# A change to a kernel

A Trainium2 kernel in raw Bass. Each change is traced through the code before it is run; then its result is given, and at the end why.

## The inputs

The reference program's inputs, by name, type and shape:

~~~text
x: float32 [8, 512, 256]
cond_256: float32 [8, 64]
cond_64: float32 [8, 64]
L0_cond_input_basis: float32 [64, 256]
L0_cond_mode_to_rank: float32 [64, 64]
L0_cond_output_basis: float32 [64, 256]
L0_ffn_router_w: float32 [256, 8]
L0_ffn_w1: float32 [8, 256, 512]
L0_ffn_w2: float32 [8, 512, 256]
L1_cond_q_right: float32 [4, 64]
L1_cond_spectral_gate: float32 [1, 1, 1, 64]
L1_ffn_wqkv: float32 [2, 256, 1536]
L1_ffn_q_scale: float32 [2, 64]
L1_ffn_k_scale: float32 [2, 64]
L1_ffn_wo: float32 [2, 512, 256]
L1_ffn_ln_g: float32 [2, 256]
L1_ffn_ln_b: float32 [2, 256]
L1_ffn_w1: float32 [2, 256, 1364]
L1_ffn_b1: float32 [2, 1364]
L1_ffn_w2: float32 [2, 682, 256]
L1_ffn_b2: float32 [2, 256]
~~~

## The kernel

This version passes the check below. Parts that the changes do not touch are left out, as marked.

~~~python
from contextlib import ExitStack
import concourse.bass as bass
from concourse import mybir
from concourse.alu_op_type import AluOpType as ALU
import numpy as np
F32 = mybir.dt.float32
BF16 = mybir.dt.bfloat16
U32 = mybir.dt.uint32
ACT = mybir.ActivationFunctionType
AX = mybir.AxisListType
P = 128
B, T, D = 8, 512, 256
DC = D // P
NW = T // P
K = 64
# ... lines 16 to 25 left out
L = 2
# ... lines 27 to 29 left out
HID = D * 4 * 2 // 3
HJ = [min(P, HID - j * P) for j in range((HID + P - 1) // P)]
NJ = len(HJ)
# ... lines 33 to 59 left out
def ffn_steps(s, l):
# ... lines 61 to 64 left out
    out += [st("gate", j=j) for j in range(NJ)] + [st("gelu")]
    out += [st("value", j=j) for j in range(NJ)] + [st("down", c=c) for c in range(DC)]
# ... lines 67 to 131 left out
def build(nc, x, cond_256, cond_64, L0_cond_input_basis, L0_cond_mode_to_rank, L0_cond_output_basis,
          L0_ffn_router_w, L0_ffn_w1, L0_ffn_w2, L1_cond_q_right, L1_cond_spectral_gate,
          L1_ffn_wqkv, L1_ffn_q_scale, L1_ffn_k_scale, L1_ffn_wo, L1_ffn_ln_g, L1_ffn_ln_b,
          L1_ffn_w1, L1_ffn_b1, L1_ffn_w2, L1_ffn_b2, rotary, out):
# ... lines 136 to 146 left out
    with ExitStack() as whole:
# ... lines 148 to 151 left out
        sb, _, sem = scope(whole)
# ... lines 153 to 156 left out
        tabs = sb("tabs", [P, L, 4, NW, DH])
        rot = sb("rot", [P, DC, D])
        wqkv = sb("wqkv", [P, L, DC, 3 * INNER])
        wo = sb("wo", [P, L, IC, D])
        w1 = sb("w1", [P, L, DC, 2 * HID])
        w2 = sb("w2", [P, L, NJ, D])
        lng = sb("lng", [P, L, DC])
        b1 = sb("b1", [P, L, 2, NJ])
        b2 = sb("b2", [P, L, DC])
        consts = sb("consts", [P, 4])
        y_row = sb("y_row", [P, B, G], U32)
        layer_weights = sem("layer_weights")
        expert_w = sem("expert_w")
        small_b = sem("small_b")
# ... lines 171 to 177 left out
        with ExitStack() as st:
            sb, ps, sem = scope(st)
            rw = sb("rw", [P, DC, E])
            lnb = sb("lnb", [P, L, DC])
            b1raw = sb("b1raw", [P, L, 2, NJ])
# ... lines 183 to 211 left out
            sc = sb("sc", [P, L, 4, DH])
# ... lines 213 to 216 left out
            iota8 = sb("iota8", [P, E + 1])
            region = sb("region", [P, E + 1])
            limit = sb("limit", [P, T * B // P])
            offset = sb("offset", [P, TILES])
            earlier = sb("earlier", [P, P], BF16)
            ones = sb("ones", [P, P])
            ones_bf = sb("ones_bf", [P, P], BF16)
            zero = sb("zero", [P, XW])
            xin = [sb(f"xin{i}", [P, NW, D]) for i in range(2)]
            xT = sb("xTa", [P, DC, T])
            projT = sb("projT", [K, T])
            hidT = sb("hidT", [K, T])
            xo = [sb(f"xo{i}", [P, 2, NW, XW]) for i in range(2)]
            lg = sb("lg", [P, NW, E])
            m8 = sb("m8", [P, NW, 8])
            i8 = sb("i8", [P, NW, 8], U32)
            i8f = sb("i8f", [P, NW, 2])
            gap = sb("gap", [P, NW])
            eg = sb("eg", [P, NW])
            den = sb("den", [P, NW])
            hits = sb("hits", [P, B + 1, G, E], BF16)
            hit_sum = sb("hit_sum", [P, E])
            hits_before = sb("hits_before", [P, E], BF16)
            cand = sb("cand", [P, G, E])
            cand_all = sb("cand_all", [P, B * G, E])
            shifts = sb("shifts", [P, B * G])
            slot_now = sb("slot_now", [P, G])
            slot = sb("slot", [P, B + 1, G])
            idx = [sb(f"idx{i}", [P, G], U32) for i in range(2)]
            spare_idx = sb("spare_idx", [P, SPARE], U32)
            pad_start = sb("pad_start", [1, E], U32)
            count = sb("count", [P, E])
            over = sb("over", [P, E, T * B // P])
            tiles = sb("tiles", [P, E + 1])
            end = sb("end", [P, E + 1])
            begin = sb("begin", [P, E + 1])
            shift = sb("shift", [P, E + 1])
            tile_a = sb("tile_a", [1, TILES, E + 1])
            tile_b = sb("tile_b", [1, TILES, E + 1])
            tile_f = sb("tile_f", [1, TILES])
            xb = ps("xb", [P, NW, 512])
            tb = [ps(f"tb{i}", [P, 512]) for i in range(2)]
            pb = ps("pb", [P, 512])
# ... lines 260 to 265 stand in the diff
            v_prep = sem("v_prep")
            a_prep = sem("a_prep")
            x_in = [sem(f"x_in{i}") for i in range(2)]
            x_full = sem("x_full")
            x_copied = sem("x_copied")
            proj_full = sem("proj_full_r")
            projT_done = sem("projT_done")
            hid_full = sem("hid_full")
            hidT_done = sem("hidT_done")
            hits_ready = sem("hits_ready")
            rank_full = sem("rank_full")
            xo_full = sem("xo_full")
            xo_copied = sem("xo_copied")
            lg_taken = sem("lg_taken")
            slot_ready = sem("slot_ready")
            scattered = [sem(f"scattered{i}") for i in range(2)]
            passed = sem("passed")
            totals = sem("totals")
            pads_ready = sem("pads_ready")
            padded = sem("padded")
            lnb_full = sem("lnb_full")
            chain = sem("chain")
            exp_done = sem("exp_done_a")
            gap_done = sem("gap_done")
            N_SMALL = 24
            PREP_QN = 3 + 3 * K + 16
            with nc.Block() as block:
                @block.sync
                def _(sp):
                    n = [0]
                    def small_load(dst, src, eng=sp):
                        eng.dma_start(dst, src, allow_slow_non_contiguous=True).then_inc(small_in, 16)
                        n[0] += 1
                    sp.dma_start(raw[:, :], L0_cond_mode_to_rank).then_inc(basis_in, 16)
                    sp.dma_start(basis[:, :], L0_cond_input_basis).then_inc(basis_in, 16)
                    sp.dma_start(outb[:, 0:D], L0_cond_output_basis).then_inc(basis_in, 16)
                    for half in range(2):
                        small_load(c256[half * K:(half + 1) * K, :], cond_256.rearrange("b k -> k b"))
                        small_load(qr[half * K:(half + 1) * K, :], L1_cond_q_right.rearrange("q k -> k q"))
                        small_load(gate[half * K:(half + 1) * K, :],
                                   L1_cond_spectral_gate.rearrange("a b c k -> k (a b c)"))
                    small_load(c64[:, :], cond_64.rearrange("b k -> k b"))
                    small_load(rw[:, :, :], L0_ffn_router_w.rearrange("(c p) e -> p c e", p=P))
                    small_load(rtab[:, :, :, :], rotary.rearrange("k (w p) d -> p k w d", p=P))
                    for l in range(L):
                        for kind, src in ((0, L1_ffn_q_scale), (2, L1_ffn_k_scale)):
                            small_load(sc[:, l, kind, :], src[l].partition_broadcast(P))
                            small_load(sc[:, l, kind + 1, 0:DH // 2],
                                       src[l, DH // 2:DH].partition_broadcast(P))
                            small_load(sc[:, l, kind + 1, DH // 2:DH],
                                       src[l, 0:DH // 2].partition_broadcast(P))
                    small_load(lng[:, :, :], L1_ffn_ln_g.rearrange("l (c p) -> p l c", p=P))
                    small_load(lnb[:, :, :], L1_ffn_ln_b.rearrange("l (c p) -> p l c", p=P))
                    small_load(b2[:, :, :], L1_ffn_b2.rearrange("l (c p) -> p l c", p=P))
# ... lines 320 to 325 stand in the diff
                        sp.dma_start(w2m[:, e, :, :], L0_ffn_w2[e].rearrange("(c p) d -> p c d", p=P)
                                     ).then_inc(expert_w, 16)
                    for l in range(L):
# ... lines 329 to 336 stand in the diff
                                     ).then_inc(layer_weights, 16)
                        sp.dma_start(w2[0:HJ[-1], l, NJ - 1, :], L1_ffn_w2[l, full:HID]
                                     ).then_inc(layer_weights, 16)
                    with sp.Fori(0, B // 2 - 1) as i:
                        for par in range(2):
                            sp.wait_ge(x_full, i * 2 * DC + (par + 1) * DC)
                            sp.dma_start(xin[par][:, :, :], XROW[i * 2 + (par + 2)]).then_inc(x_in[par], 16)
                    sp.wait_ge(pads_ready, 1)
                    for e in range(E):
                        first_row = sp.value_load(pad_start[0:1, e:e + 1], min_val=0, max_val=SLOTS - P)
                        sp.dma_start(slots_x[bass.ds(first_row, P), :], zero[:, :]).then_inc(padded, 16)
                    sp.wait_ge(padded, 16 * E)
                @block.gpsimd
                def _(pool):
                    pool.memset(ident[:, :], 0.0).then_inc(made, 1)
                    pool.memset(ones[:, :], 1.0).then_inc(made, 1)
                    pool.memset(below[:, :], 0.0).then_inc(made, 1)
                    pool.memset(mask[:, :, :, :], 0.0).then_inc(made, 1)
                    pool.memset(earlier[:, :], 1.0).then_inc(made, 1)
                    pool.memset(ones_bf[:, :], 1.0).then_inc(made, 1)
                    pool.memset(zero[:, :], 0.0).then_inc(made, 1)
                    pool.iota(iota_i[:, :], [[1, E + 1]], base=0, channel_multiplier=0).then_inc(made, 1)
                    pool.iota(region_i[:, :], [[REGION, E + 1]], base=0, channel_multiplier=0).then_inc(made, 1)
                    pool.iota(lim_i[:, :], [[P, T * B // P]], base=0, channel_multiplier=0).then_inc(made, 1)
                    pool.iota(off_i[:, :], [[P, TILES]], base=0, channel_multiplier=0).then_inc(made, 1)
                    pool.iota(spare_idx[:, :], [[P, SPARE]], base=E * REGION, channel_multiplier=1).then_inc(made, 1)
                    pool.wait_ge(made, 12)
                    pool.affine_select(out=earlier[:, :], in_=earlier[:, :], compare_op=ALU.is_gt, fill=0.0,
                                       base=0, pattern=[[1, P]], channel_multiplier=-1).then_inc(made, 1)
                    pool.affine_select(out=ident[:, :], in_=ident[:, :], compare_op=ALU.not_equal, fill=1.0,
                                       base=0, pattern=[[-1, P]], channel_multiplier=1).then_inc(made, 1)
                    pool.affine_select(out=below[:, :], in_=below[:, :], compare_op=ALU.is_ge, fill=-1.0,
                                       base=0, pattern=[[1, K]], channel_multiplier=-1).then_inc(made, 1)
                    for par in range(2):
                        cur = mask[:, par, :, par * P:(par + 1) * P]
                        prev = mask[:, par, :, (1 - par) * P:(2 - par) * P]
                        pool.affine_select(out=cur, in_=cur, compare_op=ALU.is_ge, fill=MASKED, base=0,
                                           pattern=[[0, 2], [-1, P]], channel_multiplier=1).then_inc(made, 1)
                        pool.affine_select(out=prev, in_=prev, compare_op=ALU.is_ge, fill=MASKED, base=0,
                                           pattern=[[0, 2], [1, P]], channel_multiplier=-1).then_inc(made, 1)
                    def scatter(n, par):
                        pool.wait_ge(slot_ready, n + 2)
                        pool.wait_ge(xo_copied, n + 2)
                        pool.wait_ge(passed, n + 1)
                        pool.tensor_tensor(pace[:, 8:9], pace[:, 6:7], pace[:, 7:8], ALU.add).then_inc(passed, 1)
                        for k in range(2):
                            for w in range(NW):
                                g = k * NW + w
                                pool.indirect_dma_start(
                                    out=slots_x, out_offset=bass.IndirectOffsetOnAxis(ap=idx[par][:, g:g + 1], axis=0),
                                    in_=xo[par][:, k, w, :], in_offset=None).then_inc(scattered[par], 16)
                    for n in range(SPARE):
                        pool.indirect_dma_start(
                            out=slots_x, out_offset=bass.IndirectOffsetOnAxis(ap=spare_idx[:, n:n + 1], axis=0),
                            in_=zero[:, :], in_offset=None).then_inc(scattered[n % 2], 16)
                    pool.wait_ge(v_prep, 3)
                    with pool.Fori(0, B // 2) as i:
                        for par in range(2):
                            scatter(i * 2 + par, par)
                    for s in scattered:
                        pool.wait_ge(s, 16 * G * (B // 2) + 16 * SPARE // 2)
                @block.tensor
                def _(pe):
                    pe.wait_ge(basis_in, 16 * 3)
                    pe.wait_ge(made, N_MADE)
                    n = [0]
                    def done(mm):
                        n[0] += 1
                        mm.then_inc(pe_prep, 1)
                    done(pe.matmul(rk[0:K, 0:K], raw[:, :], raw[:, :], start=True, stop=True))
                    done(pe.transpose(pb[0:K, 0:K], raw[:, :], ident[0:K, 0:K]))
                    for c in range(DC):
                        pe.transpose(tb[0][:, c * K:(c + 1) * K], outb[:, c * P:(c + 1) * P], ident[0:K, 0:K])
                    for c in range(DC):
# ... lines 411 to 420 stand in the diff
                    pe.wait_ge(v_prep, base + 1)
                    pe.matmul(pb[0:K, 0:K], rawT[:, :], UT[:, :], start=True, stop=True).then_inc(pe_prep, 1)
                    pe.wait_ge(v_prep, base + 3)
                    pe.matmul(rk[0:K, 0:1], prod[:, :], ones[0:K, 0:1], start=True, stop=True).then_inc(pe_prep, 1)
                    pe.wait_ge(small_in, 16 * N_SMALL)
                    for c in range(DC):
                        mm = pe.matmul(pb[0:K, 0:E], outbT[:, c, :], rw[:, c, :], start=(c == 0), stop=(c == DC - 1))
                    mm.then_inc(pe_prep, 1)
                    def turn_x(par, n):
                        pe.wait_ge(x_in[par], n * 16 + 16)
                        for c in range(DC):
                            for w in range(NW):
                                mm = pe.transpose(tb[c][:, w * P:(w + 1) * P], xin[par][:, w, c * P:(c + 1) * P],
                                                  ident[:, :])
                            mm.then_inc(x_full, 1)
                    def rank(b):
                        out_ = rk[:, 0:G * E].rearrange("p (g e) -> p g e", g=G)
                        mine = hits[:, bass.ds(b, 1), :, :].rearrange("p o g e -> p (o g) e")
                        pe.wait_ge(hits_ready, b + 1)
                        pe.matmul(out_, earlier[:, :], mine, start=True, stop=False)
                        pe.matmul(out_, ones_bf[:, :], hits_before[:, :].unsqueeze(1).to_broadcast([P, G, E]),
                                  start=False, stop=False)
                        for d in range(1, G):
                            mm = pe.matmul(out_[:, d:G, :], ones_bf[:, :],
                                           hits[:, bass.ds(b, 1), 0:G - d, :].rearrange("p o g e -> p (o g) e"),
                                           start=False, stop=(d == G - 1))
                        mm.then_inc(rank_full, 1)
                    def sequence(i, par, last):
                        b = i * 2 + par
                        pe.wait_ge(x_copied, b * DC + DC)
                        for c in range(DC):
                            mm = pe.matmul(pb[0:K, :], basisT[:, c, :], xT[:, c, :], start=(c == 0), stop=(c == DC - 1))
                        mm.then_inc(proj_full, 1)
                        if not last:
                            turn_x(1 - par, i + par)
                        pe.wait_ge(projT_done, b + 1)
                        pe.matmul(pb[:, :], mtr[:, :], projT[:, :], start=True, stop=True).then_inc(hid_full, 1)
                        rank(b)
                        pe.wait_ge(hidT_done, b + 1)
                        pe.wait_ge(xo_copied, b + 1)
                        for w in range(NW):
                            mm = pe.matmul(xb[:, w, 0:D + E], hidT[:, w * P:(w + 1) * P], outb[:, :],
                                           start=True, stop=True)
                        mm.then_inc(xo_full, 1)
                    pe.wait_ge(v_prep, base + 11)
                    turn_x(0, 0)
                    with pe.Fori(0, B // 2 - 1) as i:
                        for par in range(2):
                            sequence(i, par, False)
                    sequence(B // 2 - 1, 0, False)
                    sequence(B // 2 - 1, 1, True)
                    rank(B)
# ... lines 473 to 488 stand in the diff
                    def step(ins):
                        n[0] += 1
                        ins.then_inc(v_prep, 1)
                        v.wait_ge(v_prep, n[0])
                    v.wait_ge(made, N_MADE)
                    v.wait_ge(pe_prep, 3)
                    v.tensor_copy(rawT[:, :], pb[0:K, 0:K])
                    v.tensor_copy(basisT[:, :, :], tb[1][:, 0:DC * K].rearrange("p (c k) -> p c k", c=DC))
                    v.tensor_copy(outbT[:, :, :], tb[0][:, 0:DC * K].rearrange("p (c k) -> p c k", c=DC))
                    v.tensor_copy(aug[:, K:2 * K], ident[0:K, 0:K])
                    step(v.tensor_scalar(prod[:, :], ident[0:K, 0:K], 1e-4, None, ALU.mult))
                    step(v.tensor_tensor(aug[:, 0:K], rk[0:K, 0:K], prod[:, :], ALU.add))
                    v.memset(mtr[:, K:P], 0.0)
                    for k, (s, n_) in enumerate(((xo_copied, 1), (passed, 1))):
# ... lines 503 to 508 stand in the diff
                        v.wait_ge(pe_prep, 3 + k + 1)
                        step(v.reciprocal(small[:, 0:1], rk[0:K, k:k + 1]))
                        step(v.tensor_scalar(small[:, 1:2], aug[:, k:k + 1], small[:, 0:1], below[:, k:k + 1],
                                             ALU.mult, ALU.mult))
# ... lines 513 to 518 stand in the diff
                    step(v.tensor_copy(mtr[:, 0:K], pb[0:K, 0:K]))
                    step(v.tensor_tensor(prod[:, :], mtr[:, 0:K], raw[:, :], ALU.mult))
                    step(v.tensor_tensor(row[:, 0:K], aug[:, 0:K], ident[0:K, 0:K], ALU.mult))
                    step(v.tensor_reduce(small[:, 2:3], row[:, 0:K], AX.X, ALU.add))
                    v.wait_ge(a_prep, 2)
                    step(v.tensor_scalar(small[:, 5:6], small[:, 4:5], small[:, 4:5], small[:, 2:3],
                                         ALU.mult, ALU.mult))
                    step(v.tensor_scalar(small[:, 6:7], small[:, 5:6], -0.5, 1.5, ALU.mult, ALU.add))
                    v.wait_ge(pe_prep, 3 + K + 3)
                    step(v.tensor_scalar(small[:, 7:8], rk[0:K, 0:1], 0.0, 2.0, ALU.is_ge, ALU.mult))
                    step(v.tensor_scalar(small[:, 8:9], small[:, 7:8], -1.0, small[:, 6:7], ALU.add, ALU.mult))
                    step(v.tensor_scalar(srow[:, :], small[:, 8:9], small[:, 4:5], None, ALU.mult))
                    v.tensor_scalar(mean_w[:, :], ones[:, :], 1.0 / D, None, ALU.mult)
                    v.tensor_copy(ident_bf[:, :], ident[:, :])
                    v.wait_ge(pe_prep, 3 + K + 4)
                    step(v.tensor_copy(outb[:, D:D + E], pb[0:K, 0:E]))
                    v.tensor_copy(iota8[:, 0:E], iota_i[:, 0:E])
                    for dst, src in ((region, region_i), (limit, lim_i),
                                     (offset, off_i)):
                        v.tensor_copy(dst[:, :], src[:, :])
# ... lines 539 to 545 stand in the diff
                    step(v.tensor_tensor(sq8[:, 0:4], qr[:, :], qr[:, :], ALU.mult))
                    step(v.tensor_reduce(ss[:, 1:2], sq8[:, 0:4], AX.X, ALU.add))
                    step(v.tensor_scalar(ss[:, 0:2], ss[:, 0:2], 1e-8, None, ALU.add))
                    QN = n[0]
                    v.wait_ge(a_prep, 4)
                    step(v.tensor_tensor(ss[:, 4:6], ss[:, 2:4], ss[:, 2:4], ALU.mult))
                    step(v.tensor_tensor(ss[:, 4:6], ss[:, 4:6], ss[:, 0:2], ALU.mult))
                    step(v.tensor_scalar(ss[:, 4:6], ss[:, 4:6], -0.5, 1.5, ALU.mult, ALU.add))
                    step(v.tensor_tensor(ss[:, 6:8], ss[:, 4:6], ss[:, 2:4], ALU.mult))
                    step(v.tensor_scalar(ql[:, :], c256[:, 0:4], ss[:, 6:7], None, ALU.mult))
                    step(v.tensor_scalar(qr[:, :], qr[:, :], ss[:, 7:8], gate[:, 0:1], ALU.mult, ALU.mult))
                    step(v.tensor_scalar(nql[:, :], ql[:, :], -1.0, None, ALU.mult))
                    step(v.tensor_scalar(nqr[:, :], qr[:, :], -1.0, None, ALU.mult))
                    W_, X_, Y_, Z_ = 0, 1, 2, 3
                    left = [[(1, W_), (-1, X_), (-1, Y_), (-1, Z_)], [(1, X_), (1, W_), (-1, Z_), (1, Y_)],
                            [(1, Y_), (1, Z_), (1, W_), (-1, X_)], [(1, Z_), (-1, Y_), (1, X_), (1, W_)]]
                    right = [[(1, W_), (-1, X_), (-1, Y_), (-1, Z_)], [(1, X_), (1, W_), (1, Z_), (-1, Y_)],
                             [(1, Y_), (-1, Z_), (1, W_), (1, X_)], [(1, Z_), (1, Y_), (-1, X_), (1, W_)]]
                    for o in range(4):
                        for m in range(4):
                            s_, q_ = left[o][m]
                            v.tensor_copy(Lm[:, m, o:o + 1], (ql if s_ > 0 else nql)[:, q_:q_ + 1])
                            s_, q_ = right[o][m]
                            s_ = s_ if q_ == W_ else -s_
                            last = v.tensor_copy(Rm[:, o, m:m + 1], (qr if s_ > 0 else nqr)[:, q_:q_ + 1])
                    step(last)
                    for m in range(4):
                        dst = coef if m == 0 else cterm
                        step(v.tensor_tensor(dst[:, :, :], Lm[:, m, :].unsqueeze(2).to_broadcast([P, 4, 4]),
                                             Rm[:, m, :].unsqueeze(1).to_broadcast([P, 4, 4]), ALU.mult))
                        if m:
                            step(v.tensor_tensor(coef[:, :, :], coef[:, :, :], cterm[:, :, :], ALU.add))
                    for c in range(DC):
                        for half in range(2):
                            p0 = half * K
                            for o in range(4):
                                v.tensor_scalar(rot[p0:p0 + K, c, o * K:(o + 1) * K], ident[p0:p0 + K, p0:p0 + K],
                                                coef[p0:p0 + K, o, 2 * c + half:2 * c + half + 1], None, ALU.mult)
                    for l in range(L):
                        for kind in range(4):
                            last = v.tensor_tensor(tabs[:, l, kind, :, :], rtab[:, kind, :, :],
                                                   sc[:, l, kind, :].unsqueeze(1).to_broadcast([P, NW, DH]), ALU.mult)
# ... lines 588 to 595 left out
                    def place(b, par):
                        v.wait_ge(rank_full, b + 1)
                        mine = hits[:, bass.ds(b, 1), :, :].rearrange("p o g e -> p (o g) e")
                        link(b, v.tensor_tensor(cand[:, :, :], rk[:, 0:G * E].rearrange("p (g e) -> p g e", g=G),
                                                region[:, 0:E].unsqueeze(1).to_broadcast([P, G, E]), ALU.add))
                        v.tensor_tensor(cand[:, :, :], cand[:, :, :], mine, ALU.mult)
                        link(b, v.tensor_reduce(hit_sum[:, :], mine.rearrange("p g e -> p e g"), AX.X, ALU.add))
                        link(b, v.tensor_reduce(slot_now[:, :], cand[:, :, :], AX.X, ALU.add))
                        v.tensor_tensor(hits_before[:, :], hits_before[:, :], hit_sum[:, :], ALU.add)
                        v.tensor_copy(slot[:, bass.ds(b, 1), :].rearrange("p o g -> p (o g)"), slot_now[:, :])
                        v.tensor_copy(idx[1 - par][:, :], slot_now[:, :]).then_inc(slot_ready, 1)
                    with v.Fori(0, B // 2) as i:
                        for par in range(2):
# ... lines 609 to 633 left out
                                    i8f[:, :, k:k + 1].to_broadcast([P, NW, E]), ALU.is_equal)
                            last.then_inc(hits_ready, 1)
                            v.wait_ge(exp_done, b + 1)
                            link(b, v.tensor_scalar(den[:, :], eg[:, :], 1.0, 2.0, ALU.add, ALU.mult))
                            link(b, v.reciprocal(den[:, :], den[:, :]))
                            v.wait_ge(scattered[par], i * 16 * G + 16 * SPARE // 2)
                            v.tensor_copy(xo[par][:, 0, :, D], den[:, :])
                            link(b, v.tensor_tensor(xo[par][:, 1, :, D], eg[:, :], den[:, :], ALU.mult))
                            v.wait_ge(xo_copied, b + 2)
                            v.tensor_copy(xo[par][:, 1, :, 0:D], xo[par][:, 0, :, 0:D])
                            assert m[0] == CH, m[0]
                    m[0] = 0
                    place(B, 0)
                    v.wait_ge(totals, 1)
                    link(B, v.tensor_copy(count[:, :], pb[:, 0:E]))
                    v.tensor_tensor(pad_start[:, :], count[0:1, :], region[0:1, 0:E], ALU.add).then_inc(pads_ready, 1)
                    link(B, v.tensor_tensor(over[:, :, :], count[:, :].unsqueeze(2).to_broadcast([P, E, T * B // P]),
                                            limit[:, :].unsqueeze(1).to_broadcast([P, E, T * B // P]), ALU.is_gt))
                    link(B, v.tensor_reduce(tiles[:, 0:E], over[:, :, :], AX.X, ALU.add))
                    link(B, v.tensor_copy(end[:, 0:1], tiles[:, 0:1]))
                    for e in range(1, E):
                        link(B, v.tensor_tensor(end[:, e:e + 1], end[:, e - 1:e], tiles[:, e:e + 1], ALU.add))
                    v.memset(begin[:, 0:1], 0.0)
                    link(B, v.tensor_copy(begin[:, 1:E + 1], end[:, 0:E]))
                    link(B, v.tensor_scalar(end[:, :], begin[:, :], float(P), None, ALU.mult))
                    link(B, v.tensor_tensor(shift[:, :], region[:, :], end[:, :], ALU.subtract))
                    tt_ = [1, TILES, E + 1]
                    link(B, v.tensor_tensor(tile_a[:, :, :], offset[0:1, :].unsqueeze(2).to_broadcast(tt_),
                                            end[0:1, :].unsqueeze(1).to_broadcast(tt_), ALU.is_ge))
                    link(B, v.tensor_tensor(tile_b[:, :, 0:E], tile_a[:, :, 0:E], tile_a[:, :, 1:E + 1], ALU.subtract))
                    link(B, v.tensor_copy(tile_b[:, :, E:E + 1], tile_a[:, :, E:E + 1]))
                    link(B, v.tensor_tensor(tile_a[:, :, :], tile_b[:, :, :],
                                            iota8[0:1, :].unsqueeze(1).to_broadcast(tt_), ALU.mult))
                    link(B, v.tensor_reduce(tile_f[:, :], tile_a[:, :, :], AX.X, ALU.add))
                    link(B, v.tensor_copy(tile_expert[:, :], tile_f[:, :]))
                    link(B, v.tensor_tensor(tile_a[:, :, :], tile_b[:, :, :],
                                            shift[0:1, :].unsqueeze(1).to_broadcast(tt_), ALU.mult))
                    link(B, v.tensor_reduce(tile_f[:, :], tile_a[:, :, :], AX.X, ALU.add))
                    v.tensor_tensor(tile_row[:, :], tile_f[:, :], offset[0:1, :], ALU.add)
                    link(B, v.tensor_tensor(
                        cand_all[:, :, :], hits[:, 1:B + 1, :, :].rearrange("p b g e -> p (b g) e"),
                        shift[:, 0:E].unsqueeze(1).to_broadcast([P, B * G, E]), ALU.mult))
# ... lines 676 to 688 stand in the diff
                        for side in range(2):
                            f = side * HID
                            full_j = (NJ - 1) * P
                            a.dma_start(b1raw[:, l, side, 0:NJ - 1],
                                        L1_ffn_b1[l, f:f + full_j].rearrange("(j p) -> p j", p=P),
                                        allow_slow_non_contiguous=True).then_inc(small_b, 16)
                            a.dma_start(b1raw[0:HJ[-1], l, side, NJ - 1:NJ],
                                        L1_ffn_b1[l, f + full_j:f + HID].rearrange("(p o) -> p o", o=1),
                                        allow_slow_non_contiguous=True).then_inc(small_b, 16)
                    a.preload_act_table_set("natural_log_exp_and_others")
                    base = 3 + 3 * K
                    a.wait_ge(v_prep, base + 5)
                    a.activation(small[:, 3:4], small[:, 2:3], ACT.Ln).then_inc(a_prep, 1)
                    a.wait_ge(a_prep, 1)
                    a.activation(small[:, 4:5], small[:, 3:4], ACT.Exp, scale=-0.5).then_inc(a_prep, 1)
                    a.wait_ge(v_prep, PREP_QN)
                    a.activation(ss[:, 2:4], ss[:, 0:2], ACT.Ln).then_inc(a_prep, 1)
                    a.wait_ge(a_prep, 3)
                    a.activation(ss[:, 2:4], ss[:, 2:4], ACT.Exp, scale=-0.5).then_inc(a_prep, 1)
                    a.preload_act_table_set("exp_and_others")
                    def copy_x(b):
                        for c in range(DC):
                            a.wait_ge(x_full, b * DC + (c + 1))
                            a.copy(xT[:, c, :], tb[c][:, :]).then_inc(x_copied, 1)
                    def sequence(i, par, last):
                        b = i * 2 + par
                        if not last:
                            copy_x(b + 1)
                        a.wait_ge(lg_taken, b + 1)
                        a.wait_ge(scattered[par], i * 16 * G + 16 * SPARE // 2)
                        a.copy(xo[par][:, 0, :, 0:D], xb[:, :, 0:D]).then_inc(xo_copied, 1)
                        a.wait_ge(gap_done, b + 1)
                        a.activation(eg[:, :], gap[:, :], ACT.Exp).then_inc(exp_done, 1)
                    copy_x(0)
                    with a.Fori(0, B // 2 - 1) as i:
                        for par in range(2):
                            sequence(i, par, False)
                    sequence(B // 2 - 1, 0, False)
                    sequence(B // 2 - 1, 1, True)
        with ExitStack() as st:
            sb, ps, sem = scope(st)
            NB = 6
# ... lines 731 to 758 left out
            with nc.Block() as block:
                @block.sync
                def _(sp):
                    def row_of(t):
                        return sp.value_load(tile_row[0:1, bass.ds(t, 1)], min_val=0, max_val=SLOTS - P)
                    def load(k, first_row):
                        sp.dma_start(xt[k][:, :], slots_x[bass.ds(first_row, P), :]).then_inc(tile_in[k], 16)
                    for t in range(NB):
                        load(t, row_of(t))
                    def one(t, k, i, left):
                        sp.wait_ge(y_copied, t + 3)
                        sp.dma_start(SY[t], yt[k][:, :]).then_inc(y_stored[k], 16)
                        if left > NB:
                            load(k, row_of(t + NB))
                    tiles_walk(sp, one)
                    for s in y_stored:
                        sp.wait_ge(s, 16 * (TILES // NB + 1))
# ... lines 776 to 813 left out
                def _(v):
# ... lines 815 to 817 left out
                    def silu(t, k):
                        v.wait_ge(tanh_done, t + 1)
                        v.scalar_tensor_tensor(hp[k % 2][:, :], tanh[k % 2][:, :], 1.0, ub[k % 2][:, :],
                                               ALU.add, ALU.mult).then_inc(hp_ready, 1)
# ... lines 822 to 850 left out
        with ExitStack() as st:
# ... lines 852 to 876 left out
            on = sb("on", [P, INNER])
# ... lines 878 to 883 left out
            gb = sb("gb", [P, NJ, T])
            hid = sb("hid", [P, NJ, T])
# ... lines 886 to 920 left out
            def at(count, i, per_body, mul=1, add=0):
                return i * (per_body * mul) + (count * mul + add)
# ... lines 923 to 946 left out
            with nc.Block() as block:
                @block.sync
                def _(sp):
                    def fetch(n):
                        sp.dma_start(x1tok[:, :, :], XROW[n]).then_inc(loaded, 16)
                    def fetch_again(n):
                        sp.dma_start(x1out[:, :, :], x1[n]).then_inc(reloaded, 16)
                    def one(st, i, last_out=False, fetch_first=False):
                        if st["kind"] == "pick" and st["k"] == TOP - 1:
                            n = i * 2 + st["pick"]
                            sp.wait_ge(picked[TOP - 1], at(st["pick"], i, LOADS, 16 * NW, 16 * NW))
                            sp.dma_start(x1[n], x1tok[:, :, :]).then_inc(kept, 16)
                            if fetch_first:
                                sp.wait_ge(kept, 16)
                                fetch_again(0)
                        elif st["kind"] == "load" and st["load"] % 2 == 0:
                            wait_full(sp, st["use"] + 1, i)
                            fetch(i * 2 + (st["load"] + 1))
                        elif st["kind"] == "out":
                            wait_taken(sp, st["use"], i)
                            wait_taken(sp, st["use"] + 1, i)
                            sp.dma_start(out[i * 2 + st["outs"]].rearrange("(w p) d -> p w d", p=P), outt[:, :, :]
# ... lines 969 to 974 left out
                    with sp.Fori(0, ITER - 1) as i:
                        wait_full(sp, body[0]["use"] - 1, i)
# ... lines 977 to 981 left out
                    sp.wait_ge(saved, 16 * (B + 1))
                @block.tensor
                def _(pe):
# ... lines 985 to 988 left out
                    def one(st, i):
# ... lines 990 to 1090 left out
                        elif kind in ("gate", "value"):
                            j = st["j"]
                            pe.wait_ge(h_ready, at(st["ffn"], i, FFN, DC, DC))
                            a = (HID if kind == "gate" else 0) + j * P
                            o = bank(u, i)
                            for c in range(DC):
                                mm = pe.matmul(o[0:HJ[j], :], w1[:, l, c, a:a + HJ[j]], h[:, c, :],
                                               start=(c == 0), stop=(c == DC - 1))
                            mm.then_inc(proj_full, 1)
                        elif kind == "down":
                            wait_taken(pe, st["value_use"], i)
                            o = bank(u, i)
                            for j in range(NJ):
                                mm = pe.matmul(o[:, :], w2[0:HJ[j], l, j, st["c"] * P:(st["c"] + 1) * P],
                                               hid[0:HJ[j], j, :], start=(j == 0), stop=(j == NJ - 1))
# ... lines 1106 to 1119 left out
                def _(a):
                    a.preload_act_table_set("natural_log_exp_and_others")
                    def one(st, i):
# ... lines 1123 to 1177 left out
                        elif kind == "gate":
                            j = st["j"]
                            o = wait_full(a, u, i)
                            a.activation(gb[0:HJ[j], j, :], o[0:HJ[j], :], ACT.Identity,
                                         bias=b1[0:HJ[j], l, 1, j:j + 1]).then_inc(proj_taken[u % NP], 1)
                        elif kind == "gelu":
                            wait_taken(a, st["gate_use"], i)
                            a.activation(gb[:, 0:NJ - 1, :], gb[:, 0:NJ - 1, :], ACT.Gelu)
                            a.activation(gb[0:HJ[-1], NJ - 1, :], gb[0:HJ[-1], NJ - 1, :], ACT.Gelu
# ... lines 1187 to 1190 left out
                def _(pool):
# ... lines 1192 to 1197 left out
                    def one(st, i):
                        kind = st["kind"]
                        if kind == "pick":
                            n, k = st["pick"], st["k"]
                            if k == 0:
                                pool.wait_ge(loaded, at(n, i, LOADS, 16, 16))
                                pool.tensor_tensor(rows[:, :], y_row[:, bass.ds(i * LOADS + n, 1), :].rearrange(
                                    "p o g -> p (o g)"), no_rows[:, :], ALU.add).then_inc(rows_ready, 1)
# ... lines 1206 to 1209 left out
                            pool.tensor_tensor(pace[:, 0:1], pace[:, 1:2], pace[:, 1:2], ALU.add).then_inc(passed, 1)
                            for w in range(NW):
                                g = k * NW + w
                                pool.indirect_dma_start(
                                    out=x1tok[:, w, :], out_offset=None, in_=slots_y,
                                    in_offset=bass.IndirectOffsetOnAxis(ap=rows[:, g:g + 1], axis=0),
                                    compute_op=ALU.add).then_inc(picked[k], 16)
# ... lines 1217 to 1224 left out
                        elif kind == "rope":
                            for k in range(2):
                                n = 2 * st["win"] + k
                                pool.wait_ge(parts_ready, at(n, i, 2 * WIN, 1, 1))
                                pool.tensor_tensor(direct[:, k, :], direct[:, k, :], swapped[:, k, :], ALU.add
# ... lines 1230 to 1243 left out
                def _(v):
                    v.memset(outt[:, :, :], 0.0).then_inc(saved, 16)
                    def one(st, i):
# ... lines 1247 to 1263 left out
                        elif kind == "norm":
                            win = st["win"]
                            v.wait_ge(squared, at(win, i, WIN, 2, 2))
                            v.tensor_reduce(ss[:, :], qksq[:, :].rearrange("p (h d) -> p h d", h=2 * H), AX.X, ALU.add
# ... lines 1268 to 1288 left out
                        elif kind == "wo":
                            o = wait_full(v, u, i)
                            x_ = xT[s][:, st["c"], 1:T + 1]
                            v.tensor_tensor(x_, o[:, :], x_, ALU.add).then_inc(proj_taken[u % NP], 1)
# ... lines 1293 to 1302 left out
                        elif kind == "value":
# ... lines 1304 to 1307 left out
                            v.scalar_tensor_tensor(hid[0:HJ[j], j, :], o[0:HJ[j], :], b1[0:HJ[j], l, 0, j:j + 1],
                                                   gb[0:HJ[j], j, :], ALU.add, ALU.mult).then_inc(proj_taken[u % NP], 1)
                        elif kind == "down":
                            o = wait_full(v, u, i)
                            x_ = xT[s][:, st["c"], 1:T + 1]
                            v.scalar_tensor_tensor(x_, o[:, :], b2[:, l, st["c"]:st["c"] + 1], x_, ALU.add, ALU.add
                                                   ).then_inc(proj_taken[u % NP], 1)
                        elif kind == "out":
                            v.wait_ge(saved, at(st["outs"], i, OUTS, 16, 16))
                            v.wait_ge(reloaded, at(st["outs"], i, OUTS, 16, 16))
                            for k in range(2):
                                o = wait_full(v, u + k, i)
                                v.tensor_tensor(outt[:, 2 * k:2 * k + 2, :], o[:, :].rearrange("p (t d) -> p t d", t=2),
                                                x1out[:, 2 * k:2 * k + 2, :], ALU.add
# ... lines 1322 to 1338 left out
_INS = ["x", "cond_256", "cond_64", "L0_cond_input_basis", "L0_cond_mode_to_rank", "L0_cond_output_basis",
        "L0_ffn_router_w", "L0_ffn_w1", "L0_ffn_w2", "L1_cond_q_right", "L1_cond_spectral_gate",
        "L1_ffn_wqkv", "L1_ffn_q_scale", "L1_ffn_k_scale", "L1_ffn_wo", "L1_ffn_ln_g", "L1_ffn_ln_b",
        "L1_ffn_w1", "L1_ffn_b1", "L1_ffn_w2", "L1_ffn_b2"]
# ... lines 1343 to 1357 left out
~~~

## The check

Each version is built for the chip and then run in the instruction-level simulator with its race detector on. The run must end, and the outputs must be finite and agree with the reference within bounds. A version can fail by a data race, a semaphore race, a deadlock, NaN or inf, wrong values, a read of memory that it has not written, or a refusal by the build. The simulator fills memory that was never written with NaN and refuses most reads of bytes that still belong to an earlier tile.

## Change 1, to the kernel above

~~~diff
--- before.py
+++ after.py
@@ -260,6 +260,7 @@
             rk = ps("rk", [P, 512])
             lnb_b = tb[0]
             basis_in = sem("basis_in")
+            ffn_w1_in = sem("ffn_w1_in")
             small_in = sem("small_in")
             made = sem("made")
             pe_prep = sem("pe_prep")
@@ -320,6 +321,9 @@
                     assert n[0] == N_SMALL, n[0]
                     for par in range(2):
                         sp.dma_start(xin[par][:, :, :], XROW[par]).then_inc(x_in[par], 16)
+                    for l in range(L):
+                        sp.dma_start(w1[:, l, :, :], L1_ffn_w1[l].rearrange("(c p) n -> p c n", p=P)
+                                     ).then_inc(ffn_w1_in, 16)
                     for e in range(E):
                         sp.dma_start(w1m[:, e, :, :], L0_ffn_w1[e].rearrange("(c p) f -> p c f", p=P)
                                      ).then_inc(expert_w, 16)
@@ -329,8 +333,6 @@
                         sp.dma_start(wqkv[:, l, :, :], L1_ffn_wqkv[l].rearrange("(c p) n -> p c n", p=P)
                                      ).then_inc(layer_weights, 16)
                         sp.dma_start(wo[:, l, :, :], L1_ffn_wo[l].rearrange("(c p) n -> p c n", p=P)
-                                     ).then_inc(layer_weights, 16)
-                        sp.dma_start(w1[:, l, :, :], L1_ffn_w1[l].rearrange("(c p) n -> p c n", p=P)
                                      ).then_inc(layer_weights, 16)
                         full = (NJ - 1) * P
                         sp.dma_start(w2[:, l, 0:NJ - 1, :], L1_ffn_w2[l, 0:full].rearrange("(j p) n -> p j n", p=P)
@@ -411,10 +413,24 @@
                         mm = pe.transpose(tb[1][:, c * K:(c + 1) * K], basis[:, c * P:(c + 1) * P], ident[0:K, 0:K])
                     done(mm)
                     assert n[0] == 3
+                    shifts_of = [(l, side, j) for l in range(L) for side in range(2) for j in range(NJ)]
+                    def shift_product(l, side, j):
+                        col, f = (l * 2 + side) * NJ + j, side * HID + j * P
+                        for c in range(DC):
+                            mm = pe.matmul(lnb_b[0:HJ[j], col:col + 1], w1[:, l, c, f:f + HJ[j]],
+                                           lnb[:, l, c:c + 1], start=(c == 0), stop=(c == DC - 1))
+                        return mm
                     for k in range(K):
                         pe.wait_ge(v_prep, 3 + 3 * k)
                         pe.matmul(rk[0:K, k:K + k + 1], ident[0:K, k:k + 1].to_broadcast([K, K]), aug[:, k:K + k + 1],
                                   start=True, stop=True).then_inc(pe_prep, 1)
+                        if k == K // 2 - 1:
+                            pe.wait_ge(small_in, 16 * N_SMALL)
+                            pe.wait_ge(ffn_w1_in, 16 * L)
+                        if k >= K // 2 and shifts_of:
+                            mm = shift_product(*shifts_of.pop(0))
+                            if not shifts_of:
+                                mm.then_inc(lnb_full, 1)
                     base = 3 + 3 * K
                     pe.wait_ge(v_prep, base)
                     pe.transpose(rk[0:K, 0:K], aug[:, K:2 * K], ident[0:K, 0:K]).then_inc(pe_prep, 1)
@@ -473,16 +489,6 @@
                     pe.wait_ge(slot_ready, B + 1)
                     pe.matmul(pb[:, 0:E], ones_bf[:, :], hits_before[:, :], start=True, stop=True
                               ).then_inc(totals, 1)
-                    pe.wait_ge(layer_weights, 16 * 5 * L)
-                    for l in range(L):
-                        for side in range(2):
-                            for j in range(NJ):
-                                col = (l * 2 + side) * NJ + j
-                                f = side * HID + j * P
-                                for c in range(DC):
-                                    mm = pe.matmul(lnb_b[0:HJ[j], col:col + 1], w1[:, l, c, f:f + HJ[j]],
-                                                   lnb[:, l, c:c + 1], start=(c == 0), stop=(c == DC - 1))
-                    mm.then_inc(lnb_full, 1)
                 @block.vector
                 def _(v):
                     n = [0]
@@ -503,6 +509,7 @@
                         v.memset(pace[:, k:k + 1], 0.0).then_inc(s, n_)
                     v.memset(pace[:, 4:10], 0.0)
                     v.memset(hits_before[:, :], 0.0)
+                    v.memset(b1[:, :, :, :], 0.0)
                     v.memset(hits[:, 0, :, :], 0.0).then_inc(hits_ready, 1)
                     step(v.memset(small[:, :], 0.0))
                     for k in range(K):
@@ -513,6 +520,13 @@
                         live = slice(k, K + k + 1)
                         step(v.scalar_tensor_tensor(aug[:, live], rk[0:K, live], small[:, 1:2], aug[:, live],
                                                     ALU.mult, ALU.add))
+                    v.wait_ge(lnb_full, 1)
+                    v.wait_ge(small_b, 16 * 4 * L)
+                    full_j = NJ - 1
+                    pmv = lnb_b[:, 0:2 * L * NJ].rearrange("p (l s j) -> p l s j", l=L, s=2)
+                    v.tensor_tensor(b1[:, :, :, 0:full_j], pmv[:, :, :, 0:full_j], b1raw[:, :, :, 0:full_j], ALU.add)
+                    v.tensor_tensor(b1[0:HJ[-1], :, :, full_j:NJ], pmv[0:HJ[-1], :, :, full_j:NJ],
+                                    b1raw[0:HJ[-1], :, :, full_j:NJ], ALU.add)
                     v.wait_ge(pe_prep, 3 + K + 1)
                     step(v.tensor_copy(UT[:, :], rk[0:K, 0:K]))
                     v.wait_ge(pe_prep, 3 + K + 2)
@@ -539,7 +553,6 @@
                     v.memset(iota8[:, E:E + 1], 0.0)
                     for k, val in enumerate((LN_EPS, 10 * float(np.log(2.0)), 1e-8, 0.0)):
                         v.memset(consts[:, k:k + 1], val)
-                    v.memset(b1[:, :, :, :], 0.0)
                     v.wait_ge(small_in, 16 * N_SMALL)
                     step(v.tensor_tensor(sq8[:, :], c256[:, :], c256[:, :], ALU.mult))
                     step(v.tensor_reduce(ss[:, 0:1], sq8[:, :], AX.X, ALU.add))
@@ -676,13 +689,6 @@
                     link(B, v.tensor_reduce(shifts[:, :], cand_all[:, :, :], AX.X, ALU.add))
                     v.tensor_tensor(y_row[:, :, :], slot[:, 1:B + 1, :],
                                     shifts[:, :].rearrange("p (b g) -> p b g", b=B), ALU.subtract)
-                    v.wait_ge(lnb_full, 1)
-                    v.wait_ge(small_b, 16 * 4 * L)
-                    full_j = NJ - 1
-                    pmv = lnb_b[:, 0:2 * L * NJ].rearrange("p (l s j) -> p l s j", l=L, s=2)
-                    v.tensor_tensor(b1[:, :, :, 0:full_j], pmv[:, :, :, 0:full_j], b1raw[:, :, :, 0:full_j], ALU.add)
-                    v.tensor_tensor(b1[0:HJ[-1], :, :, full_j:NJ], pmv[0:HJ[-1], :, :, full_j:NJ],
-                                    b1raw[0:HJ[-1], :, :, full_j:NJ], ALU.add)
                 @block.scalar
                 def _(a):
                     for l in range(L):
~~~

### Trace

1. Hunks in order.
- Semaphore `ffn_w1_in`, added in the first stage's scope.
- SP: both `w1[:, l, :, :]` loads move before the expert weights and now increment `ffn_w1_in`.
- SP: the old `w1` load, with its `layer_weights` increment, goes.
- PE: `shifts_of` and `shift_product`; waits on `small_in` and `ffn_w1_in` at k = 31; products into `lnb_b` = `tb[0]` from k = 32.
- PE: the tail block with `pe.wait_ge(layer_weights, 16 * 5 * L)` goes.
- Vector: `memset(b1)` moves before the K loop; the two `b1` adds move after it, with waits on `lnb_full` and `small_b`.

2. Shapes. HID = 256*4*2//3 = 682, NJ = 6, HJ = [128, 128, 128, 128, 128, 42]. `shifts_of` has 2*2*6 = 24 entries. At k = 32 the first pops (0,0,0), column 0. At k = 43 entry 11 pops (0,1,5): column 11, f = 682+640 = 1322, rows 0:42, ending at 1364 = 2*HID. At k = 55 entry 23 pops (1,1,5), column 23; the list is empty and `lnb_full` gets 1. For k = 56..63 the guard `and shifts_of` is false. All 24 columns are produced exactly once.

3. Do the products overwrite live data in `tb[0]`? The outb transposes occupy columns 0:128 there. Vector reads them in `v.tensor_copy(outbT...)` after `pe_prep` 3 and before its first `step`. The products come after `pe.wait_ge(v_prep, 3 + 3 * k)`, 99 at k = 32. Vector's queue is strict FIFO, and dozens of waited steps follow that copy, so it has finished.

4. Does anything else use this bank meanwhile? PSUM is `xb` 4 banks, `tb` 2, `pb` 1, `rk` 1: eight. Vector works on `rk` during the loop, a different bank. ACT first reads `tb[0]` in `copy_x(0)`, after `x_full`. The next PE writer is `turn_x(0, 0)`, behind `v_prep` base + 11; the `b1` reads stand before step base + 1 on Vector. Both ends of the bank's new use are ordered.

5. Accumulation bits. Each product is start at c = 0 and stop at c = 1, back to back. The next start clears bits in the bank, not data, and no other group is open there. The intervening `rk` matmul is in another bank. PE finishes matmuls in program order, so `lnb_full` on the last one covers all 24.

6. Are the reads of `tb[0]` covered? Columns j 0:5 are read on 128 partitions, written with HJ = 128. Column j = 5 is read on 0:42, written on 0:42. Each add has one PSUM input and one SBUF input, both starting at partition 0, and writes fp32 SBUF: legal.

7. `b1`: the memset precedes `step(v.memset(small...))`, then 192 loop steps, then the adds. The later memset was deleted, so it cannot erase the result. `b1raw` comes from 4 DMAs per layer on ACT, 8 in all, 128 = 16*4*L. Full count is awaited.

8. Could the new waits form a cycle? SP's small loads: 6 + 3 + 12 + 3 = 24, with `lnb` among them, so 384 is reached. `ffn_w1_in` reaches 32 from two loads issued before any SP wait on PE. PE at k = 31 has already issued its matmul, so Vector finishes step 3+3*32 = 99 without PE, and then waits for k = 32. The ACT loads for `small_b` come before ACT's wait on `v_prep`. No cycle.

9. Do counts shift? The new matmuls increment neither `pe_prep` nor `v_prep`; the moved Vector instructions are not wrapped in `step`. Thus 3+K+1, base + 11 and `PREP_QN` keep their meanings.

10. The removed wait. Before the change `layer_weights` received, per layer, `wqkv`, `wo`, `w1`, `w2` main and `w2` tail: 5*16, total 160, and PE waited for all 160 in the first stage. That made the loads of `wqkv`, `wo` and `w2` complete before the first block ended, as well as `w1`. Now 4 per layer remain, total 128, and no printed instruction waits for them.

11. Is there another order? `ffn_w1_in` covers only `w1`. The third stage's `down` does `pe.matmul(o[:, :], w2[0:HJ[j], l, j, ...])` after `wait_taken(pe, st["value_use"], i)`, which concerns the activation `hid`, not the load. `wqkv` and `wo` are likewise loaded only under `layer_weights`. SP's last waits in the first block, `x_full`, `pads_ready` and `padded`, belong to other transfers. The Trainium skill's DMA page states that completion is not FIFO per issuing engine and that only a DMA's full semaphore count shows its data landed. Later SP transfers having finished therefore proves nothing about `w2`. The Trainium skill does not say that ending a block waits for DMAs in flight.

12. Lines 985 to 988 and others of the later stages are left out. An unchanged wait there for 16*5*L could never be met with a total of 128 and would hang; that cannot be read here. The printed lines show the sole visible wait gone, with the weights' DMA writes unordered against PE reads.

13. Weighing. The new PSUM use, the `b1` move and the counts close in steps 3 to 9. What stays open is step 10: SBUF writes of `wqkv`, `wo` and `w2` with no visible wait before the third stage's matmuls. The forecast is a data race between those loads and PE's reads; a hang on a hidden old count is the second possibility, and a hidden ordering that saves the version is the third.

Verdict before the run: it fails with a data race (chance of passing: 18 in 100).

### Result

The version failed with a semaphore race.

~~~text
SemaphoreRace: The program ends on core 0 but no engine of the core is ordered after these semaphore increments. Wait for each on core 0 before the program ends (a plain Pool drain also waits for Pool's own DMAs):
  semaphore $100 layer_weights: SP (I-102) (incremented it to 64), SP (I-103) (incremented it to 80), SP (I-104) (incremented it to 96), 1 more, and last SP (I-106) (incremented it to 128)
~~~

## Trying a fix

Step 10 found this fault: deleting `pe.wait_ge(layer_weights, 16 * 5 * L)` left the last increment, I-106's to 128, with no waiter, as the message says of `layer_weights`. The repair must await all 16 * 4 * L = 128; the old place on PE, which reads those weights, keeps the loads overlapped.

~~~diff
--- before.py
+++ after.py
@@ -490,4 +490,5 @@
                     pe.matmul(pb[:, 0:E], ones_bf[:, :], hits_before[:, :], start=True, stop=True
                               ).then_inc(totals, 1)
+                    pe.wait_ge(layer_weights, 16 * 4 * L)
                 @block.vector
                 def _(v):
~~~

Each layer leaves four loads on `layer_weights`, so 128 is both the total and the wait, and PE is ordered after every increment before it reads `wqkv`, `wo` or `w2`. SP issues these loads before waiting on PE, so no cycle arises. `ffn_w1_in` already has its wait for 32. The remaining risk is a hidden fault in the moved `b1` work or in an unprinted line, which steps 3 to 9 make unlikely. Chance of passing: 90 in 100.

The patched version passed the check.

The run confirms that a PE wait for 128 removes the reported fault; the patched version was not run on a chip. It cures it: all eight loads are awaited inside the first block, as before the change, and the early products stay. These loads can no longer run past PE's last instruction there. A wait in the third stage, ahead of PE's first matmul on these weights, is another place, not tried.

## Why change 1 failed

The rule comes from the message: at the program's end, some engine must be ordered after each increment that a DMA makes. Before the change, PE's wait for the full total, placed for the `w1` products, also covered `wqkv`, `wo` and `w2`. Its replacement, `pe.wait_ge(ffn_w1_in, 16 * L)`, covers only `w1`. The message lists five of the eight remaining increments, those to 64 up to 128; why the first three are not listed cannot be read from the printed lines.

Harm on a chip is unclear. The Trainium skill's page "DMA: Bandwidth & Descriptors" gives the completion semaphore as the author's ordering, and no printed line awaited one for `w2`, which `down` reads. Yet the same page says an increment lands after every earlier write of its SDMA engine. The later `padded` copies span 128 rows, so they likely use all 16 engines, and SP does wait for them. For the increments in its message, the checker did not take that wait as an order.

The trace in hindsight. Steps 10 and 11 found the lost wait, but step 13 named the wrong class: "The forecast is a data race between those loads and PE's reads". It did not ask what the check makes of increments that nobody awaits. The check lists "a semaphore race" as a failure of its own, and a race on `w2` needed more proof about what orders the stages.

Step 11's "Later SP transfers having finished therefore proves nothing about `w2`" is too strong. The skill page's example is a later transfer on one engine; `sp.wait_ge(padded, 16 * E)` awaits copies that likely run on all 16, whose increments are strongly ordered writes.

Step 12's possible hang on a hidden wait for 160 is refuted: the patched version still totals 128 and ends. The run showed no second fault.

To carry over. When a block that moves carries the only wait on a semaphore shared by several loads, list the increments that remain and find a wait for their new total, or another order that puts an engine after each of them. If nothing orders an engine after them, this checker reports a semaphore race at the program's end, even where no data race is reported.
